# How the semaphores of the two layernorm, transpose and product front ends are declared

A Trainium2 kernel in raw Bass, reviewed for correctness before it was run.

## The reference

~~~python
import numpy as np
import jax
import jax.numpy as jnp
def _softmax(x, axis=-1):
    return jax.nn.softmax(x, axis=axis)
def _gelu(x):
    return jax.nn.gelu(x, approximate=True)
def _silu(x):
    return jax.nn.silu(x)
def _sigmoid(x):
    return jax.nn.sigmoid(x)
def _layernorm(x, axis=-1, eps=1e-05):
    m = jnp.mean(x, axis=axis, keepdims=True)
    v = jnp.var(x, axis=axis, keepdims=True)
    return (x - m) / jnp.sqrt(v + eps)
def _scatter_add(tgt, idx, src, axis=0):
    return tgt.at[idx].add(src)
def _segment_sum(src, seg, n):
    return jax.ops.segment_sum(src, seg, n)
kernel_name = 'mk_adj_preln_d2_adj_r2_505a44'
def setup_inputs(seed: int=0):
    np.random.seed(seed)
    _w = jnp.asarray
    def _rec_inputs():
        import jax
        import jax.numpy as jnp
        _gk = jax.random.key(seed)
        x = -0.0002928 + 1 * jax.random.normal(jax.random.fold_in(_gk, 1), (4096, 256), jnp.float32)
        _a = jax.random.bernoulli(jax.random.fold_in(_gk, 2), 0.000976562, (4096, 4096))
        _af = _a.astype(jnp.float32)
        adj = _af
        return (x, adj)
    x, adj = _rec_inputs()
    def _L0_gnn_setup():
        import jax, jax.numpy as jnp
        import numpy as np
        N = 4096
        D_IN = 256
        D_OUT = 256
        NEG_BIG = -9000000000000000.0
        key = jax.random.key(seed)
        kx, ka, kw, kb, kn, ke = jax.random.split(key, 6)
        x = jax.random.normal(kx, (N, D_IN), dtype=jnp.float32)
        adj = (jax.random.uniform(ka, (N, N)) > 0.9).astype(jnp.float32)
        stdv = 1.0 / np.sqrt(D_OUT)
        weight = jax.random.uniform(kw, (D_IN, D_OUT), minval=-stdv, maxval=stdv, dtype=jnp.float32)
        bias = jax.random.uniform(kb, (D_OUT,), minval=-stdv, maxval=stdv, dtype=jnp.float32)
        node_w = jax.random.uniform(kn, (D_IN, 1), minval=-1.0, maxval=1.0, dtype=jnp.float32)
        stdv_e = 1.0 / np.sqrt(D_IN)
        edge_w = jax.random.uniform(ke, (D_IN, D_IN), minval=-stdv_e, maxval=stdv_e, dtype=jnp.float32)
        return {'x': x, 'adj': adj, 'weight': weight, 'bias': bias, 'node_w': node_w, 'edge_w': edge_w}
    _L0_gnn_all = _L0_gnn_setup()
    _L0_gnn_in = {k: v for k, v in _L0_gnn_all.items() if k in ('weight', 'bias', 'node_w', 'edge_w')}
    del _L0_gnn_all
    def _L1_gnn_setup():
        import jax, jax.numpy as jnp
        import numpy as np
        KAPPA = -1.0
        EPS = 1e-10
        N, D_IN, D_OUT = (4096, 256, 256)
        def _artan_k(x):
            sc = np.sqrt(-KAPPA)
            return jnp.arctanh(jnp.clip(sc * x, -1.0 + 1e-07, 1.0 - 1e-07)) / sc
        def _tan_k(x):
            sc = np.sqrt(-KAPPA)
            return jnp.tanh(sc * x) / sc
        def _clamp_abs(x, eps=EPS):
            return jnp.where(x >= 0, 1.0, -1.0) * jnp.maximum(jnp.abs(x), eps)
        def _norm(x):
            return jnp.sqrt(jnp.maximum(jnp.sum(x * x, axis=-1, keepdims=True), EPS * EPS))
        def mobius_matvec(W, x):
            x_norm = _norm(x)
            mx = x @ W
            mx_norm = _norm(mx)
            res = _tan_k(mx_norm / x_norm * _artan_k(x_norm)) * (mx / mx_norm)
            return jnp.where(mx_norm <= EPS, 0.0, res)
        def mobius_scalar_mul(r, x):
            x_norm = _norm(x)
            return _tan_k(r * _artan_k(x_norm)) * (x / x_norm)
        def weighted_midpoint_lincomb(A, X):
            gamma = jnp.maximum(2.0 / (1.0 + KAPPA * jnp.sum(X * X, axis=-1, keepdims=True)), 1e-15)
            denom = _clamp_abs(A @ (gamma - 1.0))
            nom = A @ (gamma * X)
            two_mean = nom / denom
            sq = jnp.sum(two_mean * two_mean, axis=-1, keepdims=True)
            a_mean = two_mean / (1.0 + jnp.sqrt(jnp.maximum(1.0 + KAPPA * sq, EPS)))
            alpha = jnp.sum(A, axis=-1, keepdims=True)
            return mobius_scalar_mul(alpha, a_mean)
        def logmap0(x):
            xn = _norm(x)
            return _artan_k(xn) * x / xn
        def expmap0(u):
            un = _norm(u)
            return _tan_k(un) * u / un
        key = jax.random.key(seed)
        k1, k2, k3 = jax.random.split(key, 3)
        X = jax.random.normal(k1, (N, D_IN), dtype=jnp.float32) * 0.001
        A_hat = jax.random.uniform(k2, (N, N), dtype=jnp.float32) / N
        W = jax.random.normal(k3, (D_IN, D_OUT), dtype=jnp.float32) * 0.01
        return {'X': X, 'A_hat': A_hat, 'W': W}
    _L1_gnn_all = _L1_gnn_setup()
    _L1_gnn_in = {k: v for k, v in _L1_gnn_all.items() if k in ('W',)}
    del _L1_gnn_all
    return {'x': x, 'adj': adj, 'L0_gnn_weight': _L0_gnn_in['weight'], 'L0_gnn_bias': _L0_gnn_in['bias'], 'L0_gnn_node_w': _L0_gnn_in['node_w'], 'L0_gnn_edge_w': _L0_gnn_in['edge_w'], 'L1_gnn_W': _L1_gnn_in['W']}
def reference(x, adj, L0_gnn_weight, L0_gnn_bias, L0_gnn_node_w, L0_gnn_edge_w, L1_gnn_W):
    import jax
    import jax.numpy as jnp
    def _L0_gnn_ref(x, adj, weight, bias, node_w, edge_w):
        import jax, jax.numpy as jnp
        import numpy as np
        N = 4096
        D_IN = 256
        D_OUT = 256
        NEG_BIG = -9000000000000000.0
        node_att = jax.nn.softmax(x @ node_w, axis=0)
        h = x @ edge_w
        e = h @ h.T
        e = jnp.where(adj > 0, e, NEG_BIG)
        edge_att = jax.nn.softmax(e, axis=1)
        combined_att = node_att * edge_att
        support = x @ weight
        output = adj * combined_att @ support
        return output + bias
    def _L1_gnn_ref(X, A_hat, W):
        import jax, jax.numpy as jnp
        import numpy as np
        KAPPA = -1.0
        EPS = 1e-10
        N, D_IN, D_OUT = (4096, 256, 256)
        def _artan_k(x):
            sc = np.sqrt(-KAPPA)
            return jnp.arctanh(jnp.clip(sc * x, -1.0 + 1e-07, 1.0 - 1e-07)) / sc
        def _tan_k(x):
            sc = np.sqrt(-KAPPA)
            return jnp.tanh(sc * x) / sc
        def _clamp_abs(x, eps=EPS):
            return jnp.where(x >= 0, 1.0, -1.0) * jnp.maximum(jnp.abs(x), eps)
        def _norm(x):
            return jnp.sqrt(jnp.maximum(jnp.sum(x * x, axis=-1, keepdims=True), EPS * EPS))
        def mobius_matvec(W, x):
            x_norm = _norm(x)
            mx = x @ W
            mx_norm = _norm(mx)
            res = _tan_k(mx_norm / x_norm * _artan_k(x_norm)) * (mx / mx_norm)
            return jnp.where(mx_norm <= EPS, 0.0, res)
        def mobius_scalar_mul(r, x):
            x_norm = _norm(x)
            return _tan_k(r * _artan_k(x_norm)) * (x / x_norm)
        def weighted_midpoint_lincomb(A, X):
            gamma = jnp.maximum(2.0 / (1.0 + KAPPA * jnp.sum(X * X, axis=-1, keepdims=True)), 1e-15)
            denom = _clamp_abs(A @ (gamma - 1.0))
            nom = A @ (gamma * X)
            two_mean = nom / denom
            sq = jnp.sum(two_mean * two_mean, axis=-1, keepdims=True)
            a_mean = two_mean / (1.0 + jnp.sqrt(jnp.maximum(1.0 + KAPPA * sq, EPS)))
            alpha = jnp.sum(A, axis=-1, keepdims=True)
            return mobius_scalar_mul(alpha, a_mean)
        def logmap0(x):
            xn = _norm(x)
            return _artan_k(xn) * x / xn
        def expmap0(u):
            un = _norm(u)
            return _tan_k(un) * u / un
        XW = mobius_matvec(W, X)
        AXW = weighted_midpoint_lincomb(A_hat, XW)
        return expmap0(jax.nn.relu(logmap0(AXW)))
    h = jnp.maximum(_layernorm(x, axis=-1), 0.0)
    x = x + _L0_gnn_ref(h, adj, L0_gnn_weight, L0_gnn_bias, L0_gnn_node_w, L0_gnn_edge_w)
    h = jnp.maximum(_layernorm(x, axis=-1), 0.0)
    x = x + _L1_gnn_ref(h, adj, L1_gnn_W)
    return x
_drawn_inputs = setup_inputs
def setup_inputs(seed=0):
    import zlib
    import numpy as np
    out = dict(_drawn_inputs(seed))
    spreads = {}
    factors = {'L0_gnn_weight': 8.0, 'L0_gnn_node_w': 8.0, 'L0_gnn_edge_w': 8.0}
    for name, (base, spread) in spreads.items():
        noise = np.random.default_rng([zlib.crc32(name.encode()), seed]).standard_normal(out[name].shape)
        drawn = base * np.exp(spread * noise) if base else spread * noise
        out[name] = jnp.asarray(drawn.astype(out[name].dtype))
    for name, factor in factors.items():
        out[name] = (out[name] * factor).astype(out[name].dtype)
    return out
~~~

## The kernel before

This version passed the check below.

~~~python
from contextlib import ExitStack
import concourse.bass as bass
from concourse import mybir
P = 128
ALU = mybir.AluOpType
ACT = mybir.ActivationFunctionType
F32 = mybir.dt.float32
BF16 = mybir.dt.bfloat16
I32 = mybir.dt.int32
AX = mybir.AxisListType.X
RMAX = bass.bass_isa.ReduceOp.max
RADD = bass.bass_isa.ReduceOp.add
LN_EPS = 1e-5
EPS = 1e-10
CLIP = 1.0 - 1e-7
NEG_BIG = -9000000000000000.0
GB = 4
def gnn_program(nc, x, adj, weight, bias, node_w, edge_w, W1, out):
    N, D = x.shape
    NB = N // P
    NG = NB // GB
    KD = D // P
    DY = D + 1
    DYP = DY + 3
    CH = 512
    NCH = N // CH
    TPC = CH // P
    table_h = nc.dram_tensor("table_h", [N, D], F32, kind="Internal").ap()
    table_y = nc.dram_tensor("table_y", [N, DYP], F32, kind="Internal").ap()
    rows = lambda t: t.rearrange("(b p) d -> p b d", p=P)
    x_r, out_r, th_r, ty_r = rows(x), rows(out), rows(table_h), rows(table_y)
    with ExitStack() as ctx:
        def sb(name, shape, dt=F32):
            return ctx.enter_context(nc.sbuf_tensor(name, shape, dt))
        def sem(name):
            return ctx.enter_context(nc.semaphore(name))
        bank = [ctx.enter_context(nc.psum_tensor(f"bank{i}", [P, CH], F32)) for i in range(8)]
        ident = sb("ident", [P, P])
        rhs_g = sb("rhs_g", [P, KD, DY])
        w0 = sb("w0", [P, KD, D])
        w1 = sb("w1", [P, KD, D])
        bias_bc = sb("bias_bc", [P, D])
        eps_t = sb("eps_t", [P, 1])
        GXW = 3 * D // 2
        gx = sb("gx", [P, NB, GXW])
        gx_b = gx[:, :, :].rearrange("p b c -> p (b c)").bitcast(BF16).rearrange("p (b c) -> p b c", b=NB)
        x1 = gx[:, :, 0:D]
        logit = sb("logit", [P, NB])
        natt = sb("natt", [P, NB])
        alpha = sb("alpha", [P, NB])
        col = sb("col", [P, 24, NB])
        cs = lambda k: col[:, k, :]
        xs = sb("xs", [P, 2, GB, D])
        hs = sb("hs", [P, 2, GB, D])
        hT = sb("hT", [P, 2, GB, KD, P])
        stats = sb("stats", [P, GB, 6])
        mv = sb("mv", [P, GB, 2])
        std = sb("std", [P, GB])
        rstd = sb("rstd", [P, GB])
        nmr = sb("nmr", [P, GB])
        work = sb("work", [P, 28000])
        def arena(off, *shape, dt=F32):
            n = 1
            for s in shape:
                n *= s
            words = n if dt == F32 else (n + 1) // 2
            v = work[:, off:off + words]
            if dt != F32:
                v = v.bitcast(dt)
            if len(shape) == 2:
                v = v.rearrange("p (a b) -> p a b", a=shape[0])
            if len(shape) == 3:
                v = v.rearrange("p (a b c) -> p a b c", a=shape[0], b=shape[1])
            return v, off + words
        bar = sem("bar")
        bars = {}
        def barrier(eng):
            n = bars.get(eng, 0) + 1
            bars[eng] = n
            eng.drain().then_inc(bar, 1)
            eng.wait_ge(bar, 5 * n)
        def skewed(eng, a, b, b_first=False):
            a(0, 0)
            with eng.Fori(0, NG // 2 - 1) as j:
                for k in (0, 1):
                    g = 2 * j + k
                    if b_first:
                        b(g, k)
                        a(g + 1, 1 - k)
                    else:
                        a(g + 1, 1 - k)
                        b(g, k)
            if b_first:
                b(NG - 2, 0)
                a(NG - 1, 1)
            else:
                a(NG - 1, 1)
                b(NG - 2, 0)
            b(NG - 1, 1)
        grp = lambda g: bass.ds(g * GB, GB) if not isinstance(g, int) else slice(g * GB, g * GB + GB)
        at = lambda b, n=1: bass.ds(b, n) if not isinstance(b, int) else slice(b, b + n)
        class Front:
            def __init__(self, t):
                self.x_in = [sem(f"{t}_x_in0"), sem(f"{t}_x_in1")]
                for n in ("x_used", "var", "sqrt", "rstd", "h", "t", "hT", "prod", "prod_used"):
                    setattr(self, n, sem(f"{t}_{n}"))
        f0 = Front("f0")
        f1 = Front("f1")
        def front_stats(d, f, src, g):
            for b in range(GB):
                d.bn_stats(stats[:, b, :], src[:, b, :])
            d.drain()
            for b in range(GB):
                d.bn_aggr(mv[:, b, :], stats[:, b, :])
            d.drain().then_inc(f.var, 1)
            d.wait_ge(f.sqrt, g + 1)
            d.reciprocal(rstd[:, :], std[:, :])
            d.drain()
            d.scalar_tensor_tensor(nmr[:, :], mv[:, :, 0], -1.0, rstd[:, :], ALU.mult, ALU.mult)
            d.drain().then_inc(f.rstd, 1)
        def front_norm(a, f, src, g, k):
            a.wait_ge(f.var, g + 1)
            a.activation(std[:, :], mv[:, :, 1], ACT.Sqrt, bias=eps_t[:, 0:1])
            a.drain().then_inc(f.sqrt, 1)
            a.wait_ge(f.rstd, g + 1)
            a.wait_ge(f.t, GB * (g + 1))
            for b in range(GB):
                a.activation(hs[:, k, b, :], src[:, b, :], ACT.Relu, bias=nmr[:, b:b + 1],
                             scale=rstd[:, b:b + 1]).then_inc(f.h, 1)
        def front_transpose(t, f, g, k):
            t.wait_ge(f.hT, g + 1)
            for b in range(GB):
                t.wait_ge(f.h, GB * g + b + 1)
                for c in range(KD):
                    last = t.transpose(bank[b // 2][:, ((b % 2) * KD + c) * P:((b % 2) * KD + c + 1) * P],
                                       hs[:, k, b, c * P:(c + 1) * P], ident[:, :])
                last.then_inc(f.t, 1)
        def front_hT(d, f, g, k):
            d.wait_ge(f.prod, GB * (g + 1))
            for j in range(GB // 2):
                d.wait_ge(f.t, GB * (g + 2) + 2 * j + 2)
                d.tensor_copy(hT[:, k, 2 * j:2 * j + 2, :, :].rearrange("p b c n -> p (b c n)"), bank[j][:, :])
            d.drain().then_inc(f.hT, 1)
        def front_product(t, f, rhs, n, g, k):
            t.wait_ge(f.hT, g + 2)
            t.wait_ge(f.prod_used, g + 1)
            for b in range(GB):
                for c in range(KD):
                    last = t.matmul(bank[2 + b][:, 0:n], hT[:, k, b, c, :], rhs[:, c, 0:n],
                                    start=(c == 0), stop=(c == KD - 1))
                last.then_inc(f.prod, 1)
        ew, o = arena(0, KD, D)
        ewT, o = arena(o, KD, D)
        res, o = arena(o, 2, GB, D)
        nw, o = arena(o, KD)
        s_w = sem("s_w")
        s_ident = sem("s_ident")
        s_ewT = sem("s_ewT")
        s_ewTc = sem("s_ewTc")
        s_eet = sem("s_eet")
        s_hi = sem("s_hi")
        s_rest = sem("s_rest")
        s_restfree = sem("s_restfree")
        s_th = sem("s_th")
        s_red = sem("s_red")
        s_all = sem("s_all")
        s_stored = sem("s_stored")
        s_exp = sem("s_exp")
        s_negmax = sem("s_negmax")
        hn, o = arena(0, NB, D)
        hnT, o = arena(o, KD, N)
        em, o = arena(o, N)
        ad, o = arena(o, N)
        pt, o = arena(o, 2, CH)
        stg, o = arena(o, D)
        gf, o = arena(o, D)
        gT, o = arena(o, KD, P)
        xr, o = arena(o, D)
        ag, o = arena(o, D)
        agT, o = arena(o, KD, P)
        sc, o = arena(o, 8)
        assert o <= 28000, o
        A = {n: sem("ga_" + n) for n in (
            "hn", "staged", "stage_free", "setT", "setTc", "adj", "x", "done", "g", "gT", "gTc", "scores",
            "masked", "max", "exp", "weights", "pt", "ptc", "agg", "aggc", "aggT", "aggTc", "proj")}
        def ga_sp(e):
            e.dma_start(hn, th_r).then_inc(A["hn"], 16)
            with e.Fori(0, NB) as i:
                e.wait_ge(A["done"], i + 1)
                e.dma_start(ad, adj[bass.ds(i * P, P), :]).then_inc(A["adj"], 16)
                e.dma_start(xr, x[bass.ds(i * P, P), :]).then_inc(A["x"], 16)
            e.wait_ge(A["done"], NB + 1)
        def ga_dve(d):
            d.sem_inc(A["done"], 1)
            d.sem_inc(A["masked"], 2)
            d.wait_ge(A["hn"], 16)
            with d.Fori(0, NB) as t:
                d.wait_ge(A["stage_free"], t + 1)
                d.tensor_copy(stg, hn[:, bass.ds(t, 1), :])
                d.drain().then_inc(A["staged"], 1)
            with d.Fori(0, NB) as i:
                gb = gx_b[:, bass.ds(i, 1), :]
                d.tensor_tensor(gf, gb[:, :, 0:D], gb[:, :, D:2 * D], ALU.add)
                d.drain()
                d.tensor_tensor(gf, gf, gb[:, :, 2 * D:3 * D], ALU.add)
                d.drain().then_inc(A["g"], 1)
                d.wait_ge(A["adj"], 16 * (i + 1))
                d.tensor_scalar(em, ad, 0.0, NEG_BIG, ALU.is_le, ALU.mult)
                d.drain()
                for c in range(NCH):
                    d.wait_ge(A["scores"], NCH * i + c + 1)
                    d.tensor_tensor(em[:, c * CH:(c + 1) * CH], em[:, c * CH:(c + 1) * CH],
                                    bank[c % 2][:, :], ALU.add).then_inc(A["masked"], 1)
                d.drain()
                d.tensor_reduce(sc[:, 0:1], em, AX, ALU.max)
                d.drain()
                d.tensor_scalar(sc[:, 1:2], sc[:, 0:1], -1.0, None, ALU.mult)
                d.drain().then_inc(A["max"], 1)
                d.wait_ge(A["exp"], i + 1)
                d.tensor_tensor(em, em, ad, ALU.mult)
                d.drain().then_inc(A["weights"], 1)
                d.reciprocal(sc[:, 3:4], sc[:, 2:3])
                d.wait_ge(A["x"], 16 * (i + 1))
                d.tensor_tensor(xr, xr, bias_bc[:, :], ALU.add)
                d.drain()
                d.tensor_tensor(sc[:, 4:5], sc[:, 3:4], natt[:, bass.ds(i, 1)], ALU.mult)
                d.drain()
                d.wait_ge(A["proj"], i + 1)
                d.scalar_tensor_tensor(x1[:, bass.ds(i, 1), :], bank[7][:, 0:D], sc[:, 4:5], xr, ALU.mult, ALU.add)
                d.drain().then_inc(A["done"], 1)
        def ga_pe(t):
            t.sem_inc(A["stage_free"], 1)
            with t.Fori(0, NB) as i:
                t.wait_ge(A["staged"], i + 1)
                t.wait_ge(A["setTc"], i + 1)
                for c in range(KD):
                    last = t.transpose(bank[2][:, c * P:(c + 1) * P], stg[:, c * P:(c + 1) * P], ident[:, :])
                t.drain().then_inc(A["stage_free"], 1)
                t.sem_inc(A["setT"], 1)
            t.wait_ge(A["setTc"], NB + 1)
            with t.Fori(0, NB) as i:
                t.wait_ge(A["g"], i + 1)
                for c in range(KD):
                    last = t.transpose(bank[2][:, c * P:(c + 1) * P], gf[:, c * P:(c + 1) * P], ident[:, :])
                last.then_inc(A["gT"], 1)
                t.wait_ge(A["gTc"], i + 1)
                for c in range(NCH):
                    t.wait_ge(A["masked"], NCH * i + c + 1)
                    for k in range(KD):
                        last = t.matmul(bank[c % 2][:, :], gT[:, k, :], hnT[:, k, c * CH:(c + 1) * CH],
                                        start=(k == 0), stop=(k == KD - 1))
                    last.then_inc(A["scores"], 1)
                t.wait_ge(A["weights"], i + 1)
                def add_chunk(c):
                    t.wait_ge(A["ptc"], NCH * i + c + 1)
                    for q in range(TPC):
                        n = c * TPC + q
                        last = t.matmul(bank[5][:, 0:D], pt[:, c % 2, q * P:(q + 1) * P], hn[:, n, :],
                                        start=(n == 0), stop=(n == NB - 1))
                    return last
                for c in range(NCH):
                    for q in range(TPC):
                        n = c * TPC + q
                        last = t.transpose(bank[3 + c % 2][:, q * P:(q + 1) * P], em[:, n * P:(n + 1) * P],
                                           ident[:, :])
                    last.then_inc(A["pt"], 1)
                    if c:
                        add_chunk(c - 1)
                add_chunk(NCH - 1).then_inc(A["agg"], 1)
                t.wait_ge(A["aggc"], i + 1)
                for k in range(KD):
                    last = t.transpose(bank[6][:, k * P:(k + 1) * P], ag[:, k * P:(k + 1) * P], ident[:, :])
                last.then_inc(A["aggT"], 1)
                t.wait_ge(A["aggTc"], i + 1)
                for k in range(KD):
                    last = t.matmul(bank[7][:, 0:D], agT[:, k, :], w0[:, k, :], start=(k == 0), stop=(k == KD - 1))
                last.then_inc(A["proj"], 1)
        def ga_act(a):
            a.sem_inc(A["setTc"], 1)
            with a.Fori(0, NB) as t:
                a.wait_ge(A["setT"], t + 1)
                for c in range(KD):
                    a.activation(hnT[:, c, bass.ds(t * P, P)], bank[2][:, c * P:(c + 1) * P], ACT.Copy)
                a.drain().then_inc(A["setTc"], 1)
            with a.Fori(0, NB) as i:
                a.wait_ge(A["gT"], i + 1)
                a.activation(gT.rearrange("p a b -> p (a b)"), bank[2][:, 0:D], ACT.Copy).then_inc(A["gTc"], 1)
                a.wait_ge(A["max"], i + 1)
                a.activation(em, em, ACT.Exp, bias=sc[:, 1:2], accum_out=sc[:, 2:3]).then_inc(A["exp"], 1)
                for c in range(NCH):
                    a.wait_ge(A["pt"], NCH * i + c + 1)
                    a.activation(pt[:, c % 2, :], bank[3 + c % 2][:, :], ACT.Copy).then_inc(A["ptc"], 1)
                a.wait_ge(A["agg"], i + 1)
                a.activation(ag, bank[5][:, 0:D], ACT.Copy).then_inc(A["aggc"], 1)
                a.wait_ge(A["aggT"], i + 1)
                a.activation(agT.rearrange("p a b -> p (a b)"), bank[6][:, 0:D], ACT.Copy).then_inc(A["aggTc"], 1)
        mx, o = arena(0, NB, D)
        ys, o = arena(o, 2, GB, DYP)
        assert o <= 28000
        s_mx = sem("s_mx")
        s_sq = sem("s_sq")
        s_ys = sem("s_ys")
        s_gm = sem("s_gm")
        s_tyo = [sem("s_tyo0"), sem("s_tyo1")]
        s_cc = sem("s_cc")
        s_cd = sem("s_cd")
        s_asked = sem("s_asked")
        s_answered = sem("s_answered")
        asked, answered = [0], [0]
        def ask(d):
            asked[0] += 1
            d.drain().then_inc(s_asked, 1)
            d.wait_ge(s_answered, asked[0])
        def answer(a, o_, i_, func):
            answered[0] += 1
            a.wait_ge(s_asked, answered[0])
            a.activation(o_, i_, func)
            a.drain().then_inc(s_answered, 1)
        def then(d, ins):
            d.drain()
        def root(d, i_):
            d.tensor_scalar(i_, i_, EPS * EPS, None, ALU.max)
            ask(d)
        def artanh(d, o_, i_, y, u, t):
            then(d, d.tensor_scalar(y, i_, CLIP, None, ALU.min))
            then(d, d.tensor_scalar(u, y, -1.0, 1.0, ALU.mult, ALU.add))
            then(d, d.reciprocal(t, u))
            then(d, d.scalar_tensor_tensor(y, y, 2.0, t, ALU.mult, ALU.mult))
            d.tensor_scalar(u, y, 1.0, None, ALU.add)
            ask(d)
            then(d, d.tensor_scalar(u, u, 1.0, None, ALU.subtract))
            then(d, d.tensor_scalar(t, u, 0.0, None, ALU.is_equal))
            d.tensor_tensor(u, u, t, ALU.add)
            then(d, d.tensor_tensor(o_, o_, t, ALU.add))
            then(d, d.reciprocal(t, u))
            then(d, d.scalar_tensor_tensor(o_, o_, 0.5, t, ALU.mult, ALU.mult))
            then(d, d.tensor_tensor(o_, o_, y, ALU.mult))
        S1, S2, XN, MN, ATH, Z, TH, R, Q, GAM, GR, GM1, T1, T2, T3 = (cs(k) for k in range(15))
        def mobius_dve(d):
            root(d, S1)
            root(d, S2)
            artanh(d, ATH, XN, T1, T2, T3)
            then(d, d.reciprocal(T1, XN))
            then(d, d.tensor_tensor(T1, T1, MN, ALU.mult))
            d.tensor_tensor(Z, T1, ATH, ALU.mult)
            ask(d)
            then(d, d.reciprocal(T1, MN))
            d.tensor_tensor(R, TH, T1, ALU.mult)
            then(d, d.tensor_scalar(T2, MN, EPS, None, ALU.is_gt))
            then(d, d.tensor_tensor(R, R, T2, ALU.mult))
            then(d, d.tensor_tensor(Q, R, R, ALU.mult))
            then(d, d.tensor_tensor(Q, Q, S2, ALU.mult))
            then(d, d.tensor_scalar(Q, Q, -1.0, 1.0, ALU.mult, ALU.add))
            then(d, d.reciprocal(T1, Q))
            then(d, d.tensor_scalar(GAM, T1, 2.0, 1e-15, ALU.mult, ALU.max))
            d.tensor_tensor(GR, GAM, R, ALU.mult)
            then(d, d.tensor_scalar(GM1, GAM, 1.0, None, ALU.subtract))
        def mobius_act(a):
            answer(a, XN, S1, ACT.Sqrt)
            answer(a, MN, S2, ACT.Sqrt)
            answer(a, ATH, T2, ACT.Ln)
            answer(a, TH, Z, ACT.Tanh)
        yr, o = arena(0, NB, DYP)
        nom, o = arena(o, NB, DY)
        ad2, o = arena(o, N)
        at2, o = arena(o, 2, CH)
        assert o <= 28000, o
        M = {n: sem("gm_" + n) for n in ("y", "adj", "adj_used", "t", "tc", "nom", "nomc", "alpha")}
        fs = sb("fs", [P, 2, D])
        def gm_sp(e):
            e.dma_start(yr, ty_r).then_inc(M["y"], 16)
            with e.Fori(0, NB) as i:
                e.wait_ge(M["t"], NCH * (i + 1))
                e.wait_ge(M["alpha"], i + 1)
                e.dma_start(ad2, adj[bass.ds(i * P, P), :]).then_inc(M["adj"], 16)
        def gm_pe(t):
            t.sem_inc(M["t"], NCH)
            t.wait_ge(M["y"], 16)
            with t.Fori(0, NB) as i:
                t.wait_ge(M["adj"], 16 * (i + 1))
                t.wait_ge(M["nomc"], i + 1)
                def add_chunk(c):
                    t.wait_ge(M["tc"], NCH * i + c + 1)
                    for q in range(TPC):
                        n = c * TPC + q
                        last = t.matmul(bank[5][:, 0:DY], at2[:, c % 2, q * P:(q + 1) * P], yr[:, n, 0:DY],
                                        start=(n == 0), stop=(n == NB - 1))
                    return last
                for c in range(NCH):
                    for q in range(TPC):
                        n = c * TPC + q
                        last = t.transpose(bank[3 + c % 2][:, q * P:(q + 1) * P], ad2[:, n * P:(n + 1) * P],
                                           ident[:, :])
                    last.then_inc(M["t"], 1)
                    if c:
                        add_chunk(c - 1)
                add_chunk(NCH - 1).then_inc(M["nom"], 1)
        def gm_act(a):
            a.sem_inc(M["nomc"], 1)
            with a.Fori(0, NB) as i:
                for c in range(NCH):
                    a.wait_ge(M["t"], NCH * (i + 1) + c + 1)
                    a.activation(at2[:, c % 2, :], bank[3 + c % 2][:, :], ACT.Copy).then_inc(M["tc"], 1)
                a.wait_ge(M["nom"], i + 1)
                a.activation(nom[:, bass.ds(i, 1), :], bank[5][:, 0:DY], ACT.Copy)
                a.activation(fs[:, 0, :], bank[5][:, 0:D], ACT.Square, accum_out=S0[:, bass.ds(i, 1)])
                a.drain().then_inc(M["nomc"], 1)
        def gm_dve(d):
            d.sem_inc(M["alpha"], 1)
            with d.Fori(0, NB) as i:
                d.wait_ge(M["adj"], 16 * (i + 1))
                d.tensor_reduce(alpha[:, bass.ds(i, 1)], ad2, AX, ALU.add).then_inc(M["alpha"], 1)
        S0, DN, RD, S4, WW, NN, TA, SS1, FF, S5, F3, U1, U2, U3, U4 = (cs(k) for k in range(15))
        den = nom[:, :, D]
        def midpoint_dve(d):
            then(d, d.tensor_scalar(U1, den, 0.0, None, ALU.is_ge))
            then(d, d.tensor_scalar(U1, U1, 2.0, -1.0, ALU.mult, ALU.add))
            then(d, d.tensor_tensor(DN, den, U1, ALU.mult))
            then(d, d.scalar_tensor_tensor(DN, DN, EPS, U1, ALU.max, ALU.mult))
            then(d, d.reciprocal(RD, DN))
            then(d, d.tensor_tensor(S4, S0, RD, ALU.mult))
            then(d, d.tensor_tensor(S4, S4, RD, ALU.mult))
            then(d, d.tensor_scalar(U1, S4, -1.0, 1.0, ALU.mult, ALU.add))
            d.tensor_scalar(U1, U1, EPS, None, ALU.max)
            ask(d)
            then(d, d.tensor_scalar(U2, U2, 1.0, None, ALU.add))
            then(d, d.reciprocal(WW, U2))
            then(d, d.tensor_tensor(U4, WW, WW, ALU.mult))
            then(d, d.tensor_tensor(U4, U4, S4, ALU.mult))
            then(d, d.tensor_copy(U1, U4))
            root(d, U1)
            artanh(d, TA, NN, U1, U2, U3)
            d.tensor_tensor(TA, TA, alpha[:, :], ALU.mult)
            ask(d)
            then(d, d.reciprocal(U1, NN))
            then(d, d.tensor_tensor(SS1, TA, U1, ALU.mult))
            then(d, d.tensor_tensor(U4, U4, SS1, ALU.mult))
            then(d, d.tensor_tensor(U4, U4, SS1, ALU.mult))
            root(d, U4)
            artanh(d, TA, NN, U1, U2, U3)
            then(d, d.reciprocal(U1, NN))
            then(d, d.tensor_tensor(FF, TA, U1, ALU.mult))
            then(d, d.tensor_tensor(FF, FF, SS1, ALU.mult))
            then(d, d.tensor_tensor(FF, FF, WW, ALU.mult))
            then(d, d.tensor_tensor(FF, FF, RD, ALU.mult))
        def midpoint_act(a):
            answer(a, U2, U1, ACT.Sqrt)
            answer(a, NN, U1, ACT.Sqrt)
            answer(a, TA, U2, ACT.Ln)
            answer(a, TA, TA, ACT.Tanh)
            answer(a, NN, U4, ACT.Sqrt)
            answer(a, TA, U2, ACT.Ln)
        def expmap_dve(d):
            root(d, S5)
            ask(d)
            then(d, d.reciprocal(U1, NN))
            then(d, d.tensor_tensor(F3, TA, U1, ALU.mult))
        def expmap_act(a):
            answer(a, NN, S5, ACT.Sqrt)
            answer(a, TA, NN, ACT.Tanh)
        s_u = sem("s_u")
        s_us = sem("s_us")
        s_o = sem("s_o")
        s_out = sem("s_out")
        block = ctx.enter_context(nc.Block())
        @block.sync
        def _(e):
            e.dma_start(ew, edge_w.rearrange("(c p) d -> p c d", p=P)).then_inc(s_w, 16)
            e.dma_start(nw, node_w.rearrange("(c p) d -> p (c d)", p=P), allow_slow_non_contiguous=True).then_inc(s_w, 16)
            e.dma_start(w0[:, :, :], weight.rearrange("(c p) d -> p c d", p=P)).then_inc(s_w, 16)
            e.dma_start(w1[:, :, :], W1.rearrange("(c p) d -> p c d", p=P)).then_inc(s_w, 16)
            e.dma_start(bias_bc[:, :], bias.rearrange("(a d) -> a d", a=1).broadcast_to([P, D])).then_inc(s_w, 16)
            def load(g, k):
                e.wait_ge(f0.x_used, g + 1)
                e.dma_start(xs[:, k, :, :], x_r[:, grp(g), :]).then_inc(f0.x_in[k], 16)
            def store(g, k):
                e.wait_ge(f0.h, GB * (g + 1))
                e.dma_start(th_r[:, grp(g), :], hs[:, k, :, :]).then_inc(s_th, 16)
                e.wait_ge(s_th, 16 * (g + 1))
                e.sem_inc(s_stored, 1)
            e.sem_inc(s_stored, 2)
            load(0, 0)
            skewed(e, lambda g, k: load(g + 1, 1 - k) if not isinstance(g, int) or g + 1 < NG else None, store)
            barrier(e)
            ga_sp(e)
            barrier(e)
            def store_y(g, k):
                e.wait_ge(s_ys, g + 1)
                e.dma_start(ty_r[:, grp(g), :], ys[:, k, :, :]).then_inc(s_tyo[k], 16)
            for g in range(NG):
                store_y(g, g % 2)
            for k in (0, 1):
                e.wait_ge(s_tyo[k], 16 * NG // 2)
            barrier(e)
            gm_sp(e)
            barrier(e)
            for g in range(NG):
                e.wait_ge(s_o, GB * (g + 1))
                e.dma_start(out_r[:, grp(g), :], x1[:, grp(g), :]).then_inc(s_out, 16)
            e.wait_ge(s_out, 16 * NG)
        @block.gpsimd
        def _(p):
            p.memset(ident[:, :], 0.0)
            p.memset(eps_t[:, :], LN_EPS)
            p.memset(ys[:, :, :, :], 0.0)
            p.drain()
            p.affine_select(out=ident[:, :], in_=ident[:, :], compare_op=ALU.not_equal, fill=1.0, base=0,
                            pattern=[[-1, P]], channel_multiplier=1)
            p.drain().then_inc(s_ident, 1)
            def split(g, k):
                for b in range(GB):
                    blk = at(g * GB + b)
                    p.wait_ge(s_rest, GB * g + b + 1)
                    p.tensor_copy(gx_b[:, blk, D:2 * D], res[:, k, b, :])
                    p.drain()
                    p.tensor_tensor(gx_b[:, blk, 2 * D:3 * D], res[:, k, b, :], gx_b[:, blk, D:2 * D],
                                    ALU.subtract)
                p.drain().then_inc(s_restfree, 1)
            p.sem_inc(s_restfree, 2)
            with p.Fori(0, NG // 2) as j:
                split(2 * j, 0)
                split(2 * j + 1, 1)
            p.wait_ge(s_red, 1)
            p.partition_all_reduce(cs(1)[:, 0:1], cs(0)[:, 0:1], P, RMAX)
            p.drain().then_inc(s_all, 1)
            p.wait_ge(s_exp, 1)
            p.partition_all_reduce(cs(1)[:, 2:3], cs(0)[:, 2:3], P, RADD)
            p.drain().then_inc(s_all, 1)
            for _ in range(4):
                barrier(p)
        @block.scalar
        def _(a):
            a.sem_inc(f0.x_used, 2)
            a.wait_ge(s_ident, 1)
            def norm(g, k):
                a.wait_ge(f0.var, g + 1)
                a.activation(std[:, :], mv[:, :, 1], ACT.Sqrt, bias=eps_t[:, 0:1])
                a.drain().then_inc(f0.sqrt, 1)
                a.wait_ge(f0.rstd, g + 1)
                a.wait_ge(f0.t, GB * (g + 1))
                a.wait_ge(s_stored, g + 1)
                for b in range(GB):
                    a.activation(hs[:, k, b, :], xs[:, k, b, :], ACT.Relu, bias=nmr[:, b:b + 1],
                                 scale=rstd[:, b:b + 1]).then_inc(f0.h, 1)
                a.drain().then_inc(f0.x_used, 1)
            def hi(g, k):
                for b in range(GB):
                    a.wait_ge(f0.prod, GB * (g + 2) + b + 1)
                    a.activation(gx_b[:, at(g * GB + b), 0:D], bank[2 + b][:, 0:D], ACT.Copy).then_inc(s_hi, 1)
            skewed(a, norm, hi)
            a.wait_ge(s_negmax, 1)
            a.activation(natt[:, :], logit[:, :], ACT.Exp, bias=cs(1)[:, 1:2], accum_out=cs(0)[:, 2:3])
            a.drain().then_inc(s_exp, 1)
            barrier(a)
            ga_act(a)
            barrier(a)
            def norm1(g, k):
                front_norm(a, f1, x1[:, grp(g), :], g, k)
                a.wait_ge(f1.h, GB * (g + 1))
                for b in range(GB):
                    a.activation(fs[:, 0, :], hs[:, k, b, :], ACT.Square, accum_out=S1[:, at(g * GB + b)])
                    a.drain()
            def mx_out(g, k):
                for b in range(GB):
                    a.wait_ge(f1.prod, GB * (g + 2) + b + 1)
                    a.activation(mx[:, at(g * GB + b), :], bank[2 + b][:, 0:D], ACT.Copy)
                    a.activation(fs[:, 1, :], bank[2 + b][:, 0:D], ACT.Square, accum_out=S2[:, at(g * GB + b)])
                    a.drain()
                a.sem_inc(f1.prod_used, 1)
            a.sem_inc(f1.prod_used, 1)
            skewed(a, norm1, mx_out)
            a.drain().then_inc(s_sq, 1)
            mobius_act(a)
            a.wait_ge(s_gm, 1)
            for g in range(NG):
                if g >= 2:
                    a.wait_ge(s_tyo[g % 2], 16 * (g // 2))
                for b in range(GB):
                    n = g * GB + b
                    a.activation(ys[:, g % 2, b, 0:D], mx[:, n, :], ACT.Copy, scale=GR[:, n:n + 1])
                    a.activation(ys[:, g % 2, b, D:DY], GM1[:, n:n + 1], ACT.Copy)
                a.drain().then_inc(s_ys, 1)
            barrier(a)
            gm_act(a)
            barrier(a)
            midpoint_act(a)
            a.wait_ge(s_u, 1)
            for n in range(NB):
                a.activation(nom[:, n, 0:D], nom[:, n, 0:D], ACT.Relu, scale=FF[:, n:n + 1])
                a.drain()
                a.activation(fs[:, 0, :], nom[:, n, 0:D], ACT.Square, accum_out=S5[:, n:n + 1])
            a.drain().then_inc(s_us, 1)
            expmap_act(a)
        @block.tensor
        def _(t):
            for f in (f0, f1):
                t.sem_inc(f.t, 2 * GB)
                t.sem_inc(f.prod, 2 * GB)
            t.wait_ge(s_ident, 1)
            t.wait_ge(s_w, 80)
            for r in range(KD):
                for c in range(KD):
                    last = t.transpose(bank[6][:, (c * KD + r) * P:(c * KD + r + 1) * P],
                                       ew[:, r, c * P:(c + 1) * P], ident[:, :])
            last.then_inc(s_ewT, 1)
            t.wait_ge(s_ewTc, 1)
            for r in range(KD):
                for c in range(KD):
                    last = t.matmul(bank[7][:, r * D:(r + 1) * D], ewT[:, c, r * P:(r + 1) * P], ewT[:, c, :],
                                    start=(c == 0), stop=(c == KD - 1))
            last.then_inc(s_eet, 1)
            t.wait_ge(s_eet, 2)
            skewed(t, lambda g, k: front_transpose(t, f0, g, k),
                   lambda g, k: front_product(t, f0, rhs_g, DY, g, k), b_first=True)
            barrier(t)
            ga_pe(t)
            barrier(t)
            skewed(t, lambda g, k: front_transpose(t, f1, g, k),
                   lambda g, k: front_product(t, f1, w1, D, g, k), b_first=True)
            barrier(t)
            gm_pe(t)
            barrier(t)
        @block.vector
        def _(d):
            d.wait_ge(s_ewT, 1)
            d.tensor_copy(ewT.rearrange("p a b -> p (a b)"), bank[6][:, :])
            d.drain().then_inc(s_ewTc, 1)
            d.wait_ge(s_eet, 1)
            d.tensor_copy(rhs_g[:, :, 0:D], bank[7][:, :].rearrange("p (a b) -> p a b", a=KD))
            d.wait_ge(s_w, 80)
            d.tensor_copy(rhs_g[:, :, D], nw)
            d.drain().then_inc(s_eet, 1)
            for f in (f0, f1):
                d.sem_inc(f.hT, 1)
            d.sem_inc(f0.prod_used, 1)
            def first(g, k):
                d.wait_ge(f0.x_in[k], 8 * (g - k) + 16)
                front_stats(d, f0, xs[:, k, :, :], g)
                front_hT(d, f0, g, k)
            def rest(g, k):
                d.wait_ge(s_restfree, g + 1)
                for b in range(GB):
                    d.wait_ge(s_hi, GB * g + b + 1)
                    d.tensor_tensor(res[:, k, b, :], bank[2 + b][:, 0:D], gx_b[:, at(g * GB + b), 0:D],
                                    ALU.subtract).then_inc(s_rest, 1)
                    d.tensor_copy(logit[:, at(g * GB + b)], bank[2 + b][:, D:DY])
                d.drain().then_inc(f0.prod_used, 1)
            skewed(d, first, rest)
            d.tensor_reduce(cs(0)[:, 0:1], logit[:, :], AX, ALU.max)
            d.drain().then_inc(s_red, 1)
            d.wait_ge(s_all, 1)
            d.tensor_scalar(cs(1)[:, 1:2], cs(1)[:, 0:1], -1.0, None, ALU.mult)
            d.drain().then_inc(s_negmax, 1)
            d.wait_ge(s_all, 2)
            d.reciprocal(cs(1)[:, 3:4], cs(1)[:, 2:3])
            d.drain()
            d.tensor_scalar(natt[:, :], natt[:, :], cs(1)[:, 3:4], None, ALU.mult)
            barrier(d)
            ga_dve(d)
            barrier(d)
            def first1(g, k):
                front_stats(d, f1, x1[:, grp(g), :], g)
                front_hT(d, f1, g, k)
            with d.Fori(0, NG // 2) as j:
                first1(2 * j, 0)
                first1(2 * j + 1, 1)
            d.wait_ge(s_sq, 1)
            mobius_dve(d)
            d.drain().then_inc(s_gm, 1)
            barrier(d)
            gm_dve(d)
            barrier(d)
            midpoint_dve(d)
            d.drain().then_inc(s_u, 1)
            d.wait_ge(s_us, 1)
            expmap_dve(d)
            d.drain()
            for n in range(NB):
                d.scalar_tensor_tensor(x1[:, n, :], nom[:, n, 0:D], F3[:, n:n + 1], x1[:, n, :], ALU.mult,
                                       ALU.add).then_inc(s_o, 1)
_INS = ['x', 'adj', 'L0_gnn_weight', 'L0_gnn_bias', 'L0_gnn_node_w', 'L0_gnn_edge_w', 'L1_gnn_W']
def kernel(**inputs):
    import numpy as np
    import concourse.bacc as bacc
    from concourse.bass_utils import run_bass_kernel_spmd
    nc = bacc.Bacc("TRN2", target_bir_lowering=False, num_devices=1)
    arrays, args = {}, []
    for name in _INS:
        a = np.ascontiguousarray(inputs[name])
        arrays[f"in_{name}"] = a
        args.append(nc.dram_tensor(f"in_{name}", a.shape, mybir.dt.from_np(a.dtype), kind="ExternalInput").ap())
    out = nc.dram_tensor("out_0", inputs['x'].shape, F32, kind="ExternalOutput").ap()
    gnn_program(nc, *args, out)
    return run_bass_kernel_spmd(nc, [arrays], core_ids=[0]).results[0]["out_0"]
~~~

## The change

The `Front` class holds the semaphores that tie the engines together in the layernorm, transpose and first-product pipeline used once per layer. The rewrite spells out each semaphore as a named attribute, where before a loop called `setattr` over a tuple of names. The attributes can then be found by a text search and read at a glance, while the pipeline keeps its schedule and its arithmetic.

~~~diff
--- before.py
+++ after.py
@@ -101,10 +101,17 @@
         at = lambda b, n=1: bass.ds(b, n) if not isinstance(b, int) else slice(b, b + n)
         class Front:
             def __init__(self, t):
                 self.x_in = [sem(f"{t}_x_in0"), sem(f"{t}_x_in1")]
-                for n in ("x_used", "var", "sqrt", "rstd", "h", "t", "hT", "prod", "prod_used"):
-                    setattr(self, n, sem(f"{t}_{n}"))
+                self.x_used = sem(f"{t}_x_used")
+                self.var = sem(f"{t}_var")
+                self.sqrt = sem(f"{t}_sqrt")
+                self.rstd = sem(f"{t}_rstd")
+                self.h = sem(f"{t}_h")
+                self.t = sem(f"{t}_t")
+                self.hT = sem(f"{t}_hT")
+                self.prod = sem(f"{t}_prod")
+                self.prod_used = sem(f"{t}_prod_used")
         f0 = Front("f0")
         f1 = Front("f1")
         def front_stats(d, f, src, g):
             for b in range(GB):
~~~

## The check

The check is the build for the chip, then a run in the instruction-level simulator with its race detector on. The run must end, and the outputs must be finite and agree with the reference within bounds. The ways it can end:

A. it passes
B. a data race: two accesses to the same memory (SBUF, PSUM or DRAM) that nothing orders, a PSUM bank conflict among them
C. a semaphore race: a wait that different increments can meet, or an increment or clear that is not ordered with a wait and can change what the wait sees
D. deadlock or hang: instructions wait on each other for ever, whether the build finds the cycle, the simulator stops, or the run times out
E. NaN or inf turns up in an output or on the way
F. wrong values: finite, but they differ from the reference by more than the check allows
G. a read of memory that was never written or still holds another tile's data, or an access out of bounds
H. the build refuses the kernel: no space, an operand or instruction that the hardware rules do not allow, or a check of the builder such as low-precision accumulation
I. the chip stops the program with an error

## The review, before the run

The edit stays inside `Front.__init__`. The questions are whether the same semaphores exist, under the same attributes, as distinct objects, in the same order of allocation, and whether every user still finds the one it means.

**Names and aliasing.** The old tuple was `x_used, var, sqrt, rstd, h, t, hT, prod, prod_used`. The new lines assign those nine attributes in that order, each with its own `sem(...)` call. No two attributes share a call, and none was dropped. Each name string matches its attribute: `self.hT = sem(f"{t}_hT")`, `self.h = sem(f"{t}_h")`, `self.prod_used = sem(f"{t}_prod_used")`.

**Shadowing.** This is the place that deserves the least trust. The parameter is called `t`, and one attribute is `self.t`. The line `self.t = sem(f"{t}_t")` binds an attribute and leaves the local `t` as the string `"f0"` or `"f1"`. The later names `f"{t}_hT"`, `f"{t}_prod"` and `f"{t}_prod_used"` therefore still format correctly. The old `setattr` behaved the same way.

**Allocation.** `x_in` is still made first, then the nine, so the order in which the context stack enters them is unchanged. Each front has 11 semaphores, 22 in all. With `bar`, 14 in the first `s_` group, 23 in `A`, 10 in the second `s_` group, 8 in `M` and 4 at the end, the total is 82. The Trainium skill's overview page gives 256 per NeuronCore.

**Counts through these semaphores, with `GB` = 4 and `NG` = 8:**
- `f.t` is primed with 8. `a.wait_ge(f.t, GB * (g + 1))` asks for 12 at g = 2, which is reached only after group 0's four transposes, so `hs[:, k]` is free when rewritten. `front_hT` asks for 10 and then 12 at g = 0, matching blocks 0–1 and 2–3.
- `f.prod` is primed with 8. `d.wait_ge(f.prod, GB * (g + 1))` asks for 12 at g = 2, after group 0's products have read `hT[:, 0]`. `hi` and `mx_out` ask for 9 to 12 at g = 0.
- `f.hT` is primed with 1. Transposes wait for g + 1, so banks 0 and 1 have been copied out. Products wait for g + 2, so this group's copy is complete.
- `f.prod_used` is primed with 1, by vector for `f0` and by scalar for `f1`. Product g waits for g + 1, so banks 2 to 5 have been drained.
- `f.var`, `f.sqrt` and `f.rstd` each rise once per group and are waited at g + 1.
- `f0.x_used` is primed with 2. The load of group 2 waits for 3, which `norm(0)` supplies.
- `f0.x_in[k]` is waited at `8 * (g - k) + 16`: 16 and 32 for groups 0 and 2, and likewise for groups 1 and 3. One buffer has one semaphore, so two DMAs in flight cannot mix counts.
- `f.h` rises by 4 per group. The transposes wait block by block, and the store waits for `GB * (g + 1)`.
- `f1.x_used` and `f1.x_in` are created and never used, as before.

**Everything else.** No instruction, wait, access pattern, buffer size or dtype changes. SBUF use, with `work` at 112,000 bytes and `gx` at 49,152 per partition, is as before. The PSUM banks, `has_written` groups, `ident` and `ys` fills, `artanh` handling and bf16 split are those of the version that passed. Python resolves `f.h`, `f.t` and the rest through ordinary attribute access, and the class has no `__slots__` or property to interfere.

A fault would need a misspelt attribute, a repeated semaphore or a changed order. Comparing the nine lines with the tuple rules out all three. The emitted instruction stream should be identical.

Chances: A 97%, B 0.5%, C 0.5%, D 0.5%, E 0.2%, F 0.5%, G 0.2%, H 0.5%, I 0.1%.

Forecast: A.

## The result

The version passed the check.

## Why

The version passed, as the one before it did. The diff replaces a `setattr` loop over nine names with nine explicit assignments in `Front.__init__`. It leaves every instruction, wait and buffer alone. What remained at risk was which semaphore object each attribute names.

**Nine attributes, nine objects.** Each line from `self.x_used = sem(f"{t}_x_used")` to `self.prod_used = sem(f"{t}_prod_used")` makes its own `sem` call, in the order of the old tuple. Suppose `prod_used` had been bound to the same object as `prod`. The tensor engine primes that one with `t.sem_inc(f.prod, 2 * GB)`, which is 8. The wait `t.wait_ge(f.prod_used, g + 1)` asks for at most 8 with `NG` = 8, so it would always be met. Products could then overwrite banks 2 to 5 while `hi`, `rest` or `mx_out` still read them.

**Two fronts, two sets.** The assignments go to `self` inside `__init__`, so `f0` and `f1` own separate semaphores. Bound once on the class, they would be shared. `f.var` would stand at 8 after the first layer, and `a.wait_ge(f.var, g + 1)` in the second could pass before any `bn_aggr` of that layer had written `mv`.

**The local `t`.** `self.t = sem(f"{t}_t")` sets an attribute and leaves the string `t` alone, so the three names formatted after it still carry `f0` or `f1`. Had the line been `t = sem(...)`, any use of `f.t`, such as the tensor engine's `t.sem_inc(f.t, 2 * GB)`, would have found no attribute `t`.

**Counts that depend on the right binding.** These are unchanged.
- `f.t` starts at 8. `a.wait_ge(f.t, GB * (g + 1))` needs 12 at group 2, which the four increments of group 0's transposes, one per block, supply. That protects `hs[:, k]` from being rewritten while the transposes read it; in the first layer the store's read is covered by `a.wait_ge(s_stored, g + 1)`.
- `f.prod` starts at 8. `d.wait_ge(f.prod, GB * (g + 1))` needs 12 at group 2, so `hT[:, 0]` has been read by group 0's products before it is rewritten.
- `f.hT` starts at 1. The transposes need g + 1 and the products g + 2, which keeps banks 0 and 1 and the `hT` slot in order.
- `f.prod_used` starts at 1 and rises once per group, after the readers of banks 2 to 5 have finished.

**What the evidence does not settle.** No listing of emitted instructions is shown for either version, so that the two are identical is read from the Python. The failing variants above were not run. How the builder treats two semaphores given the same name string is not shown.

## On a chip

No chip run is shown, and the edit adds nothing for a chip to decide, which rests on the code. For the kernel as a whole, the accuracy of the `Sqrt`, `Exp`, `Ln` and `Tanh` activations on silicon stays open: the Trainium skill's page "ScalarE: Activation LUTs" describes table fits with error budgets, up to a loose one for sqrt.

## The review in hindsight

The forecast of A was right. The deciding step was the line-by-line comparison of the nine assignments with the old tuple: "No two attributes share a call, and none was dropped."

The point marked as least trustworthy, the parameter `t` beside the attribute `self.t`, was a fair suspicion. It was closed by noting that an attribute binding does not rebind the local.

The counts for `f.t`, `f.prod`, `f.hT` and `f.prod_used` hold when worked again, and so does the total of 82 semaphores. What the review calls "group 0's four transposes" are eight transposes with four increments, and in the first layer `hs[:, k]` is free only once the `s_stored` wait is met as well. The statement that the instruction stream should be identical is an inference from the source. The pass agrees with it without proving it. The review did not work out what a shared or class-level semaphore would have done. That would have shown which slip the comparison was guarding against, but it does not change the outcome.

## What to carry to other kernels

When a change only rewrites how semaphores are declared, check four things: the same set of names, one object per name, one set per instance, and the same order of creation. Then take one wait with a large primed value and ask whether it would be met at once if two names shared an object. A wait of this greater-or-equal kind that is met too early does not block, so where semaphores are only incremented, such aliasing would show, if at all, as something other than a hang, such as a race, wrong values or a read of memory that was never written.
